# Two transformer layers with attention and mixture-of-experts over a batch

A Trainium2 kernel in raw Bass, and a series of changes to it. Each change is traced through the code, then its result is given.

The kernel gives each engine its own instruction stream and runs all five through a `Fori` over the batch. Order between engines comes only from semaphores: each `wait` helper asks for `it * per[name] + n`, where `PER` holds the increments that one pass makes. PSUM is divided into two ring pairs in banks 0 to 3, a value bank 4, two row-maximum banks 5 and 6, and a small bank 7, each claimed and freed by counts. The sync engine moves the split queries and keys `q3` and `k3` through the DRAM scratch `scr` into the stacks `qst` and `kst`. The scalar engine (ACT) loads `x`, runs the activations and stores `acc` to `out`, while the vector engine (DVE), the tensor engine (PE) and Pool do the rest of the arithmetic.

## The inputs

The reference program's inputs, by name, type and shape:

~~~text
L0_attn_x: float32 [16, 512, 128]
L0_attn_Wq: float32 [128, 128]
L0_attn_Wk: float32 [128, 128]
L0_attn_Wv: float32 [128, 128]
L0_attn_Wo: float32 [128, 128]
L0_attn_rel: float32 [16, 129]
L0_attn_ln_gamma: float32 [128]
L0_attn_ln_beta: float32 [128]
L0_ffn_norm1_w: float32 [128]
L0_ffn_norm2_w: float32 [128]
L0_ffn_Wq: float32 [128, 128]
L0_ffn_Wdkv: float32 [64, 128]
L0_ffn_Wuk: float32 [128, 64]
L0_ffn_Wuv: float32 [128, 64]
L0_ffn_Wo: float32 [128, 128]
L0_ffn_ln_g: float32 [64]
L0_ffn_ln_b: float32 [64]
L0_ffn_gate_w: float32 [4, 128]
L0_ffn_gate_b: float32 [4]
L0_ffn_W1: float32 [4, 512, 128]
L0_ffn_b1: float32 [4, 512]
L0_ffn_W2: float32 [4, 128, 512]
L0_ffn_b2: float32 [4, 128]
L1_attn_W1: float32 [256, 128]
L1_attn_b1: float32 [256]
L1_attn_W2: float32 [128, 256]
L1_attn_b2: float32 [128]
L1_attn_Wq: float32 [128, 128]
L1_attn_Wk: float32 [128, 128]
L1_attn_Wv: float32 [128, 128]
L1_attn_Wo: float32 [128, 128]
L1_ffn_gate_w: float32 [32, 128]
L1_ffn_gate_bias: float32 [32]
L1_ffn_w_gate: float32 [32, 64, 128]
L1_ffn_w_up: float32 [32, 64, 128]
L1_ffn_w_down: float32 [32, 128, 64]
L1_ffn_sh_gate: float32 [128, 128]
L1_ffn_sh_up: float32 [128, 128]
L1_ffn_sh_down: float32 [128, 128]
~~~

## The kernel

This version passes the check below. Parts that the changes do not touch are left out, as marked.

~~~python
import concourse.bass as bass
from concourse import mybir
from contextlib import ExitStack
import numpy as np
F32 = mybir.dt.float32
BF16 = mybir.dt.bfloat16
ALU = mybir.AluOpType
ACT = mybir.ActivationFunctionType
AX = mybir.AxisListType
T, D, H, DH = 512, 128, 16, 8
TT = T // 128
HID0, E0 = 2048, 4
E1, TOPK, GROUPS, TOPG = 32, 8, 8, 4
HT = HID0 // 128
MASKED = -1e30
CONSTANTS = [-0.5, 0.5, 1e-5, 1e-6, 1.0, -1.0, 1.0 / D]
RSQ8 = float(1.0 / np.sqrt(8.0))
UNITS = [(a, half) for a in range(3) for half in range(2)]
CAUSAL_STEPS = [[(0, 0)], [(1, 0), (3, 384)], [(2, 0)]]
FULL_STEPS = [[(k, 0)] for k in range(4)]
def steps_of(a):
    return FULL_STEPS if a == 2 else CAUSAL_STEPS
def first_query(a, kt):
    return 0 if a == 2 else 128 * kt
def step_width(a, s):
    return sum(T - first_query(a, kt) for kt, _ in steps_of(a)[s])
def max_items(u):
    return [("mx", u, hl, qt) for hl in range(8) for qt in range(TT)]
def exp_items(u):
    s_n = len(steps_of(UNITS[u][0]))
    out = []
    for n in range(2 * s_n):
        out += [("st", u, n // s_n, pair, n % s_n) for pair in range(2)]
        if n >= 2 and (n - 1) % s_n == 0:
            out.append(("fin", u, (n - 2) // s_n))
        if n >= 1:
            out.append(("pv", u, (n - 1) // s_n, (n - 1) % s_n))
    return out + [("pv", u, 1, s_n - 1), ("fin", u, 1)]
def merged(exps, maxes, lead):
    out, m = list(exps[:lead]), 0
    rest = exps[lead:]
    for n, item in enumerate(rest):
        out.append(item)
        upto = (n + 1) * len(maxes) // len(rest)
        out += maxes[m:upto]
        m = upto
    return out
SEGMENTS = [
# ... lines 49 to 57 left out
def uses_of(kinds, segments):
    return [i for k in segments for i in SEGMENTS[k] if i[0] in kinds]
RING = (["zT", "qk0", "v0", "q1", "k1", "v1"] + uses_of(["st"], range(5))
        + [("moe0", n) for n in range(HT // 2)] + ["hT", "hid", "met", "qk2", "v2"]
        + uses_of(["st"], range(5, 8)) + [("moe1", n) for n in range(HT + 1)])
ROWMAX = uses_of(["mx"], range(8)) + [("comb", n) for n in range(HT)]
SMALL = (["latT"] + uses_of(["fin", "mrow", "woT", "wo"], range(5)) + ["z2T", "gate0", "ohT", "y0"]
         + uses_of(["fin", "mrow", "woT", "wo"], range(5, 8)) + ["gate1", "combT", "y1"])
PVS = (uses_of(["pv"], range(5)), uses_of(["pv"], range(5, 8)))
PV = [("quad", u, g) for u in range(4) for g in range(2)] + ["down0"] \
    + [("quad", u, g) for u in (4, 5) for g in range(2)] + ["down1"]
PROBS = (uses_of(["st"], range(5)) + [("moe0", n) for n in range(HT // 2)]
         + uses_of(["st"], range(5, 8)) + [("moe1", n) for n in range(HT + 1)])
RI, MI, SI, PI, QI = ({k: n for n, k in enumerate(x)} for x in (RING, ROWMAX, SMALL, PV, PROBS))
PER = dict(
    ring_full=len(RING), ring_free0=2 * ((len(RING) + 1) // 2), ring_free1=2 * (len(RING) // 2),
    max_full=len(ROWMAX), max_free0=(len(ROWMAX) + 1) // 2, max_free1=len(ROWMAX) // 2,
    small_full=len(SMALL), small_free=len(SMALL), pv_full=len(PV), pv_free=len(PV),
    probs_used=len(PROBS), x_in=16, out_done=16, stats=3, rstd=4, xn=2, za=1, zb=1,
    hi=6, parts=6, scr_w=3 * 6 * 16, stk0=3 * 14 * 16, stk1=3 * 14 * 16, nmax0=3 * 64, nmax1=3 * 64,
    nmax_parts=6, roped=2, acc=2, ssq=2, z2=1, onehot=1, squares=1, vrow=1,
    logm=2, lns=1, metric=1, x0=1, comb=1, comb_hi=1, combS=1, silu=HT + 1, dve=55, pool=35,
)
def layers_kernel(nc, batches, x, out, w0, w1, w1k, w2, m0_up, m0_down, m0_b2, m0_gate, m1_gate_w,
                  m1_up_w, m1_down_w, m1_shared, m1_router, cols, rows, rel_t, rel_s, mask_t, mask_s,
                  causal_t, causal_s, rope_cos, rope_sin, eye, eye_b, pick0, pick1, ones2, zeros2, per):
    counted = {}
    scr = nc.dram_tensor("scratch_parts", (3, 2, H, 3, DH, T), BF16, kind="Internal").ap()
    ctx = ExitStack()
    with ctx:
        def sb(name, shape, dt=F32):
            return ctx.enter_context(nc.sbuf_tensor(name, shape, dt))
        W0 = sb("W0", [128, 4, 128])
        W1 = sb("W1", [128, 448])
        W1k = sb("W1k", [64, 3, 128])
        W2 = sb("W2", [128, 8, 128])
# ... lines 94 to 148 left out
        PS = ctx.enter_context(nc.psum_tensor("PS", [128, 8, T], F32))
        PVB, SMB = 4, 7
        SM = PS[:, SMB, :]
        SM_rows = SM.rearrange("p (t c) -> p t c", t=TT)
        PVT = PS[:, PVB, :]
        sem = {n: ctx.enter_context(nc.semaphore(n)) for n in PER}
        loads = ctx.enter_context(nc.semaphore("loads"))
        built = ctx.enter_context(nc.semaphore("built"))
        rel_in = ctx.enter_context(nc.semaphore("rel_in"))
        bias = ctx.enter_context(nc.semaphore("bias"))
# ... lines 159 to 166 left out
        LOADS = [(W0, w0), (W1, w1), (W1k, w1k), (W2, w2), (up0, m0_up), (down0, m0_down),
# ... lines 168 to 171 left out
        N_LOADS = 16 * (len(LOADS) + 9)
        def rows_of(t, n):
            return t[:, n * 128:(n + 1) * 128]
        def bank(res, key):
            return {"ring": lambda: 2 * (RI[key] % 2), "max": lambda: 5 + MI[key] % 2}[res]()
        def stack_ready(u):
            return f"stk{u % 2}", (u // 2 + 1) * 14 * 16
        def nmax_ready(u):
            return f"nmax{u % 2}", (u // 2 + 1) * 64
        def unfused(engine):
            n = 0 if engine is nc.vector else 1
            engine.tensor_tensor(spare[:, n:n + 1], const[:, 0, 0:1], const[:, 0, 0:1], ALU.mult)
        def stack_freed(u):
            return RI[("st", u - 2, 1, 1, len(steps_of(UNITS[u - 2][0])) - 1)] + 1 if u >= 2 else 0
        @block.sync
        def _(sp):
            for t, d in LOADS:
                sp.dma_start(t[:], d).then_inc(loads, 16)
            sp.wait_ge(built, 4)
            sp.dma_start(b2row[0:E0, :], m0_b2).then_inc(loads, 16)
            for s in range(2):
                for g in range(2):
                    sp.dma_start(kst[64 * g + 48:64 * g + 50, s], ones2).then_inc(loads, 16)
            for s in range(2):
                for g in range(2):
                    sp.dma_start(qst[64 * g + 48:64 * g + 50, s, g::2], zeros2).then_inc(loads, 16)
            tab = probs[:].rearrange("p a b t -> p (a b t)")
            sp.dma_start(tab, rel_t).then_inc(rel_in, 16)
            sp.dma_start(h1[:, 0, 0:256], mask_t).then_inc(rel_in, 16)
            sp.dma_start(h1[:, 1, 0:256], mask_s).then_inc(rel_in, 16)
            sp.wait_ge(bias, H + 5)
            sp.dma_start(tab, rel_s).then_inc(rel_in, 16)
            with sp.Fori(0, batches) as it:
                def wait(name, n):
                    sp.wait_ge(sem[name], it * per[name] + n)
                def store_parts(a):
                    wait("parts", 2 * a + 2)
                    for n, t in enumerate((q3, k3)):
                        for r in range(3):
                            sp.dma_start(scr[a, n, :, r], t[:, r, :]).then_inc(sem["scr_w"], 16)
                def load_stack(u):
                    a, hf = UNITS[u]
                    s = u % 2
                    name = sem[f"stk{s}"]
                    wait("ring_full", stack_freed(u))
                    for g in range(2):
                        sp.dma_start(qst[64 * g + 48:64 * g + 50, s, g::2], zeros2).then_inc(name, 16)
                    wait("scr_w", 96 * (a + 1))
                    for n, t in enumerate((qst, kst)):
                        src = scr[a, n, 8 * hf:8 * hf + 8].rearrange("(p g) r d t -> g (r d) p t", g=2)
                        for g in range(2):
                            dst = t[:, s, g::2] if n == 0 else t[:, s]
                            r0 = 64 * g
                            second, third = ((0, 16), (0, 8)) if n == 0 else ((8, 24), (16, 24))
                            sp.dma_start(dst[r0:r0 + 24], src[g]).then_inc(name, 16)
                            sp.dma_start(dst[r0 + 24:r0 + 40], src[g, second[0]:second[1]]).then_inc(name, 16)
                            sp.dma_start(dst[r0 + 40:r0 + 48], src[g, third[0]:third[1]]).then_inc(name, 16)
                def load_nmax(u):
                    s = u % 2
                    wait("small_free", SI[("mrow", u)] + 1)
                    for g in range(2):
                        for part in range(2):
                            sp.dma_start(qst[64 * g + 48 + part:64 * g + 49 + part, s, g::2],
                                         nmrow[8 * part + g:8 * part + 8:2, :]).then_inc(sem[f"nmax{s}"], 16)
                store_parts(0)
                load_stack(0)
                load_stack(1)
                store_parts(1)
                load_nmax(0)
                load_stack(2)
                load_nmax(1)
                load_stack(3)
                load_nmax(2)
                load_nmax(3)
                store_parts(2)
                load_stack(4)
                load_stack(5)
                load_nmax(4)
                load_nmax(5)
            sp.wait_ge(sem["scr_w"], batches * per["scr_w"])
        @block.tensor
        def _(pe):
            pe.wait_ge(loads, N_LOADS)
            pe.wait_ge(bias, 2 * H + 8)
            pe.wait_ge(built, 6)
            with pe.Fori(0, batches) as it:
                def wait(name, n):
                    pe.wait_ge(sem[name], it * per[name] + n)
                def claim_ring(key):
                    n = RI[key]
                    wait(f"ring_free{n % 2}", 2 * (n // 2))
                    return 2 * (n % 2)
                def claim_max(key):
                    n = MI[key]
                    wait(f"max_free{n % 2}", n // 2)
                    return 5 + n % 2
                def claim_small(key):
                    wait("small_free", SI[key])
                def drained(key):
                    n = RI[key]
                    wait(f"ring_free{n % 2}", 2 * (n // 2) + 2)
                def transposes(dst, src, n=TT, width=128):
                    for t in range(n):
                        mm = nc.tensor.transpose(dst[0:width, t * 128:(t + 1) * 128], src[:, t, :], ident[:])
                    return mm
                def by_rows(dst, lhs, rhs, width=128, k=128):
                    for t in range(TT):
                        mm = nc.tensor.matmul(dst[:, t * width:(t + 1) * width], rows_of(lhs, t)[0:k], rhs,
                                              start=True, stop=True)
                    return mm
# ... lines 282 to 284 left out
                wait("zb", 1)
                transposes(PS[:, b + 1, :], zb).then_inc(sem["ring_full"], 1)
                drained("zT")
                b = claim_ring("qk0")
                nc.tensor.matmul(PS[:, b, :], W0[:, 0, :], zaT, start=True, stop=True)
                nc.tensor.matmul(PS[:, b + 1, :], W0[:, 1, :], zaT, start=True, stop=True)\
                    .then_inc(sem["ring_full"], 1)
                b = claim_ring("v0")
                by_rows(PS[:, b + 1, :], zbT, W1[:, 256:320], width=64)
                by_rows(PS[:, b, :], zaT, W0[:, 2, :]).then_inc(sem["ring_full"], 1)
                b = claim_ring("q1")
                nc.tensor.matmul(PS[:, b, :], W1[:, 0:128], zbT, start=True, stop=True)
                nc.tensor.matmul(PS[:, b + 1, :], W1[:, 128:256], zbT, start=True, stop=True)\
                    .then_inc(sem["ring_full"], 1)
                claim_small("latT")
                drained("v0")
                for t in range(TT):
                    mm = nc.tensor.matmul(SM[0:64, t * 128:(t + 1) * 128], lat[:, t, :], ident[:], start=True, stop=True)
                mm.then_inc(sem["small_full"], 1)
                wait("small_free", SI["latT"] + 1)
                latT = rk
                b = claim_ring("k1")
                nc.tensor.matmul(PS[:, b, :], W1k[:, 0, :], latT[0:64], start=True, stop=True)
                nc.tensor.matmul(PS[:, b + 1, :], W1k[:, 1, :], latT[0:64], start=True, stop=True)\
                    .then_inc(sem["ring_full"], 1)
                b = claim_ring("v1")
                by_rows(PS[:, b, :], latT, W1k[:, 2, :], k=64).then_inc(sem["ring_full"], 1)
                def row_max(u, hl, qt):
                    a, hf = UNITS[u]
# ... lines 314 to 411 left out
                def down0_tiles(n):
                    drained(("moe0", n))
                    slot = QI[("moe0", n)] % 4
                    for i in range(2):
                        mm = nc.tensor.matmul(PVT, down0[:, 2 * n + i, :], probs[:, slot, i, :],
                                              start=False, stop=(2 * n + i == HT - 1))
                    mm.then_inc(sem["probs_used"], 1)
                wait("pv_free", PI["down0"])
                nc.tensor.matmul(PVT, b2row[:], ohT[:], start=True, stop=False)
                for n in range(HT // 2):
                    b = claim_ring(("moe0", n))
                    for i in range(2):
                        tile = 2 * n + i
                        nc.tensor.matmul(PS[:, b + i, :], sel0[:, tile // TT, :], penT[:], start=True, stop=False)
                        mm = nc.tensor.matmul(PS[:, b + i, :], up0[:, tile, :], z2T, start=False, stop=True)
                    mm.then_inc(sem["ring_full"], 1)
                    if n >= 1:
                        down0_tiles(n - 1)
                down0_tiles(HT // 2 - 1)
                wait("pv_free", PI["down0"] + 1)
                claim_small("y0")
                for t in range(TT):
# ... lines 434 to 438 left out
                wait("vrow", 1)
                transposes(PS[:, b + 1, :], zb).then_inc(sem["ring_full"], 1)
                drained("hT")
                hT, vT, hmT = zaT, zbT, t1
                b = claim_ring("hid")
                for i in range(2):
                    mm = nc.tensor.matmul(PS[:, b + i, :], W2[:, 4 + i, :], hmT, start=True, stop=True)
                mm.then_inc(sem["ring_full"], 1)
                drained("hid")
                b = claim_ring("met")
                for i in range(2):
                    mm = nc.tensor.matmul(PS[:, b, :], W2[:, 6 + i, :], h1[:, i, :], start=(i == 0), stop=(i == 1))
                mm.then_inc(sem["ring_full"], 1)
                b = claim_ring("qk2")
                nc.tensor.matmul(PS[:, b, :], W2[:, 0, :], vT, start=True, stop=True)
                nc.tensor.matmul(PS[:, b + 1, :], W2[:, 1, :], vT, start=True, stop=True)\
                    .then_inc(sem["ring_full"], 1)
                b = claim_ring("v2")
                by_rows(PS[:, b, :], vT, W2[:, 2, :]).then_inc(sem["ring_full"], 1)
                for seg in range(5, 8):
                    attend(SEGMENTS[seg])
# ... lines 460 to 467 left out
                def down1_tile(n):
                    drained(("moe1", n)) if n == HT else wait(f"max_free{MI[('comb', n)] % 2}",
                                                              MI[("comb", n)] // 2 + 1)
                    lhs = shared[:, 2, :] if n == HT else dw1[:, n, :]
                    nc.tensor.matmul(PVT, lhs, probs[:, QI[("moe1", n)] % 4, 0, :], start=(n == 0), stop=(n == HT))\
                        .then_inc(sem["probs_used"], 1)
                wait("pv_free", PI["down1"])
                for n in range(HT + 1):
                    b = claim_ring(("moe1", n))
                    gw, uw = (shared[:, 0, :], shared[:, 1, :]) if n == HT else (gw1[:, n, :], uw1[:, n, :])
                    nc.tensor.matmul(PS[:, b, :], gw, hT, start=True, stop=True)
                    nc.tensor.matmul(PS[:, b + 1, :], uw, hT, start=True, stop=True).then_inc(sem["ring_full"], 1)
                    if n < HT:
                        b = claim_max(("comb", n))
# ... lines 482 to 485 left out
                down1_tile(HT)
                wait("pv_free", PI["down1"] + 1)
                claim_small("y1")
                for t in range(TT):
                    mm = nc.tensor.transpose(SM[:, t * 128:(t + 1) * 128], rows_of(t2, t), ident[:])
                mm.then_inc(sem["small_full"], 1)
        @block.scalar
        def _(act):
            act.wait_ge(loads, N_LOADS)
            act.wait_ge(built, 6)
            tab = probs[:].rearrange("p a b t -> p (a b t)").rearrange("p (h c) -> p h c", h=H)
            act.wait_ge(bias, H)
            act.activation(biasT[:, 0], tab, ACT.Copy).then_inc(bias, 1)
            act.wait_ge(bias, 2 * H + 5)
            act.activation(biasS[:, 0], tab, ACT.Copy).then_inc(bias, 1)
            act.dma_start(xt[:], x[0].rearrange("(t p) c -> p t c", p=128)).then_inc(sem["x_in"], 16)
            with act.Fori(0, batches) as it:
                def wait(name, n):
                    act.wait_ge(sem[name], it * per[name] + n)
                def full(key):
                    wait("ring_full", RI[key] + 1)
                    return 2 * (RI[key] % 2), sem[f"ring_free{RI[key] % 2}"]
                def small(key):
                    wait("small_full", SI[key] + 1)
                def by_token(dst, src, scale):
                    for t in range(TT):
                        last = act.activation(dst[:, t, :], src[:, t, :], ACT.Copy, scale=scale[:, t:t + 1])
                    return last
                def v_columns(v):
                    return v[:].rearrange("p t h c -> p (t h) c")[:, :, 0:DH]
                def v_source(b):
                    return PS[:, b, :].rearrange("p (n d) -> p n d", d=DH)
                wait("rstd", 1)
                wait("xn", 1)
                by_token(za, xn, st[:, 4, :]).then_inc(sem["za"], 1)
                b, free = full("zT")
                act.activation(zaT, PS[:, b, :], ACT.Identity, scale=gamma, bias=beta).then_inc(free, 1)
                act.activation(zbT, PS[:, b + 1, :], ACT.Copy, scale=norm1).then_inc(free, 1)
                b, _ = full("qk0")
                wait("scr_w", 0)
                act.activation(q3[:, 0, :], PS[:, b, :], ACT.Copy, scale=RSQ8).then_inc(sem["hi"], 1)
                act.activation(k3[:, 2, :], PS[:, b + 1, :], ACT.Copy).then_inc(sem["hi"], 1)
                b, free = full("v0")
                act.activation(v_columns(va), v_source(b), ACT.Copy).then_inc(free, 1)
                small("latT")
                wait("parts", 2)
                act.activation(rk[0:64], SM[0:64], ACT.Identity, scale=ln_g[0:64], bias=ln_b[0:64])\
                    .then_inc(sem["small_free"], 1)
                wait("scr_w", 96)
                wait("roped", 1)
                act.activation(q3[:, 0, :], qf, ACT.Copy).then_inc(sem["hi"], 1)
                b, free = full("v1")
# ... lines 538 to 540 left out
                def attend(items):
                    for item in items:
                        kind, u = item[0], item[1]
                        if kind == "mrow":
# ... lines 545 to 547 left out
                            act.activation(nmrow[:], PS[0:16, SMB, :].bitcast(BF16)[:, 0:T], ACT.Copy)\
                                .then_inc(sem["small_free"], 1)
                        elif kind == "st":
                            a = UNITS[u][0]
                            n, w = QI[item], step_width(a, item[4])
                            wait("probs_used", max(n - 3, 0))
                            b, free = full(item)
                            act.activation(probs[:, n % 4, :, 0:w], PS[:, b:b + 2, 0:w], ACT.Exp,
                                           scale=1.0 if a == 0 else RSQ8).then_inc(free, 2)
                        elif kind == "pv" and item[3] == len(steps_of(UNITS[u][0])) - 1:
                            q = PI[("quad", u, item[2])]
                            if q >= 1 and ("quad", u, item[2]) != ("quad", 0, 0):
                                prev = PV[q - 1] if PV[q - 1] != "down0" else PV[q - 2]
                                wait("small_full", SI[("fin",) + prev[1:]] + 1)
                            wait("probs_used", QI[("st", u, item[2], 1, item[3])] + 1)
                            act.activation(oq[:], PVT, ACT.Copy).then_inc(sem["pv_free"], 1)
                        elif kind == "woT":
                            small(item)
                            act.activation(oT[:], SM, ACT.Copy).then_inc(sem["small_free"], 1)
                for seg in range(5):
                    attend(SEGMENTS[seg])
                wait("acc", 2)
                act.dma_start(xt[:], x[it + 1].rearrange("(t p) c -> p t c", p=128)).then_inc(sem["x_in"], 16)
                wait("small_free", SI[("wo", 1)] + 1)
                for t in range(TT):
                    last = act.activation(za[:, t, :], x2[:, t, :], ACT.Square, accum_out=st[:, 6, t:t + 1])
# ... lines 574 to 576 left out
                small("z2T")
                act.activation(zaT, SM, ACT.Copy, scale=norm2).then_inc(sem["small_free"], 1)
                for n in range(0, HT // 2, 2):
                    m = QI[("moe0", n)]
                    wait("probs_used", m - 3)
                    b, free = full(("moe0", n))
                    for i in range(2):
                        act.activation(probs[:, m % 4, i, :], PS[:, b + i, :], ACT.Relu, bias=b1e[2 * n + i])\
                            .then_inc(free, 1)
                wait("probs_used", QI[("moe0", HT // 2 - 1)] + 1)
                act.activation(t2, PVT, ACT.Copy).then_inc(sem["pv_free"], 1)
                wait("logm", 1)
                act.activation(st[:, 10, :], st[:, 9, :], ACT.Ln).then_inc(sem["lns"], 1)
# ... lines 590 to 598 left out
                b, _ = full("qk2")
                wait("scr_w", 192)
                act.activation(k3[:, 2, :], PS[:, b + 1, :], ACT.Copy).then_inc(sem["hi"], 1)
                wait("metric", 1)
# ... lines 603 to 605 left out
                for seg in range(5, 8):
                    attend(SEGMENTS[seg])
                wait("small_free", SI[("wo", 2)] + 1)
                for t in range(TT):
                    last = act.activation(zb[:, t, 1:], za[:, t, 1:], ACT.Square, accum_out=st[:, 6, t:t + 1])
                last.then_inc(sem["ssq"], 1)
                small("gate1")
                act.activation(lg[:, 0].rearrange("p t e -> p (t e)"), SM[:, 0:TT * E1], ACT.Exp, scale=-1.0)\
                    .then_inc(sem["small_free"], 1)
                small("combT")
                act.activation(combS[0:E1], SM[0:E1], ACT.Copy).then_inc(sem["comb_hi"], 1)
                for n in range(HT + 1):
# ... lines 618 to 621 left out
                    act.activation((rq, rk)[n % 2], PS[:, b, :], ACT.Silu).then_inc(sem["silu"], 1)
                wait("probs_used", QI[("moe1", HT)] + 1)
                act.activation(t2, PVT, ACT.Copy).then_inc(sem["pv_free"], 1)
                wait("small_free", SI["y1"] + 1)
                act.dma_start(out[it].rearrange("(t p) c -> p t c", p=128), acc[:]).then_inc(sem["out_done"], 16)
            act.wait_ge(sem["out_done"], batches * 16)
            act.wait_ge(sem["x_in"], batches * 16 + 16)
        @block.vector
        def _(dve):
# ... lines 631 to 640 left out
                dve.tensor_tensor(tab, tab, parts[:, 0], ALU.subtract).then_inc(bias, 1)
                dve.wait_ge(bias, base + H + 2)
                if n == 0:
                    dve.tensor_copy(parts[:, 1], tab).then_inc(bias, 1)
                    dve.wait_ge(bias, base + H + 3)
                    dve.tensor_tensor(parts[:, 2], tab, parts[:, 1], ALU.subtract).then_inc(bias, 2)
                    dve.wait_ge(bias, base + H + 5)
                else:
                    dve.tensor_copy(parts[:, 1], tab).then_inc(bias, 1)
                    dve.wait_ge(bias, base + H + 3)
            with dve.Fori(0, batches) as it:
                def wait(name, n):
                    dve.wait_ge(sem[name], it * per[name] + n)
                def step(instruction):
                    count[0] += 1
                    instruction.then_inc(sem["dve"], 1)
                    wait("dve", count[0])
                def full(key):
                    wait("ring_full", RI[key] + 1)
                    return 2 * (RI[key] % 2), sem[f"ring_free{RI[key] % 2}"]
                def small(key):
                    wait("small_full", SI[key] + 1)
                def statistics(src, width=128):
                    for t in range(TT):
                        last = dve.bn_stats(bst[:, t, :], src[:, t, 0:width])
                    step(last)
                    unfused(nc.vector)
                    for t in range(TT):
                        last = dve.bn_aggr(mv[:, t, :], bst[:, t, :])
                    last.then_inc(sem["stats"], 1)
                def normalise(dst, src, rstd):
                    for t in range(TT):
                        last = dve.tensor_scalar(dst[:, t, :], src[:, t, :], mv[:, t, 0:1], rstd[:, t:t + 1],
                                                 ALU.subtract, ALU.mult)
                    return last
# ... lines 676 to 696 left out
                def attend(items):
                    for item in items:
# ... lines 699 to 712 left out
                        elif kind == "fin":
# ... lines 714 to 717 left out
                            dve.tensor_tensor(otok[:, :, c0:c0 + 32].rearrange("p t (j d) -> p t j d", d=DH),
                                              ps[:, :, :, 0:DH], rcp[:].unsqueeze(3).broadcast_to((128, TT, 4, DH)),
                                              ALU.mult).then_inc(sem["small_free"], 1)
                        elif kind == "wo":
                            small(item)
                            if u == 0:
                                wait("acc", 1)
                                dve.tensor_tensor(acc[:], acc[:], SM_rows, ALU.add).then_inc(sem["small_free"], 1)
                            elif u == 1:
                                dve.tensor_tensor(x2[:], xn[:], SM_rows, ALU.add).then_inc(sem["small_free"], 1)
                            else:
                                step(dve.tensor_scalar(za[:], SM_rows, 0.1, 8.0, ALU.mult, ALU.min))
                                dve.tensor_scalar(za[:], za[:], -8.0, None, ALU.max).then_inc(sem["small_free"], 1)
                for seg in range(5):
                    attend(SEGMENTS[seg])
# ... lines 733 to 829 left out
                wait("comb_hi", 1)
                dve.tensor_tensor(rq[0:E1], SM[0:E1], combS[0:E1], ALU.subtract).then_inc(sem["small_free"], 1)
                wait("small_free", SI["combT"] + 1)
                dve.tensor_copy(combS[32:64], rq[0:E1])
                step(dve.tensor_copy(k3[0:E1, 0, :], rq[0:E1]))
                dve.tensor_tensor(combS[64:96], rq[0:E1], k3[0:E1, 0, :], ALU.subtract).then_inc(sem["combS"], 1)
                for n in range(HT + 1):
# ... lines 837 to 840 left out
                    if n < HT:
# ... lines 842 to 845 left out
                        wait("max_full", c + 1)
                        wait("probs_used", m - 3)
                        dve.tensor_tensor(probs[:, m % 4, 0, :], s, PS[:, 5 + c % 2, :], ALU.mult)\
                            .then_inc(sem[f"max_free{c % 2}"], 1)
                    else:
                        wait("probs_used", m - 3)
                        dve.tensor_tensor(probs[:, m % 4, 0, :], s, PS[:, b + 1, :], ALU.mult).then_inc(free, 2)
                small("y1")
                dve.tensor_tensor(acc[:], acc[:], SM_rows, ALU.add).then_inc(sem["small_free"], 1)
            counted["dve"] = count[0]
        @block.gpsimd
        def _(pool):
# ... lines 858 to 863 left out
            last.then_inc(built, 1)
            for t in (va, vb):
                pool.memset(t[:], 0.0)
            pool.memset(ohT[:], 0.0)
            pool.memset(penT[:], 0.0)
            pool.memset(combS[:], 0.0)
            pool.memset(st[:], 0.0).then_inc(built, 1)
            pool.wait_ge(built, 5)
            for t in (va, vb):
                last = pool.memset(t[:].rearrange("p t h c -> p (t h) c")[:, :, DH:DH + 1], 1.0)
            last.then_inc(built, 1)
            pool.wait_ge(built, 6)
            with pool.Fori(0, batches) as it:
                def wait(name, n):
                    pool.wait_ge(sem[name], it * per[name] + n)
                def step(instruction):
                    count[0] += 1
                    instruction.then_inc(sem["pool"], 1)
                    wait("pool", count[0])
                def with_constant(dst, src, op, c):
                    return pool.tensor_tensor(dst, src, const[:, CONSTANTS.index(c), :], op)
                def add(dst, src, c):
                    return with_constant(dst, src, ALU.add, c)
                def at_least(dst, src, c):
                    unfused(nc.gpsimd)
                    return pool.tensor_scalar(dst, src, c, None, ALU.max)
                def power(dst, src, c):
                    return with_constant(dst, src, ALU.pow, c)
                def parts(dst, mid, lo, rest):
                    unfused(nc.gpsimd)
                    step(pool.tensor_copy(dst[:, mid, :], rest))
                    pool.tensor_tensor(dst[:, lo, :], rest, dst[:, mid, :], ALU.subtract)\
                        .then_inc(sem["parts"], 1)
                S = [st[:, n, :] for n in range(16)]
# ... lines 898 to 900 left out
                step(pool.tensor_tensor(S[2], S[0], S[0], ALU.mult))
                step(pool.tensor_tensor(S[3], S[2], mv[:, :, 1], ALU.mult))
                step(add(S[4], S[3], 1e-5))
                step(power(S[4], S[4], -0.5))
                step(add(S[2], S[3], 1e-6))
                power(S[2], S[2], -0.5).then_inc(sem["rstd"], 1)
                wait("rstd", 1)
                wait("xn", 1)
                unfused(nc.gpsimd)
                for t in range(TT):
                    last = pool.tensor_scalar(zb[:, t, :], xn[:, t, :], S[2][:, t:t + 1], None, ALU.mult)
                last.then_inc(sem["zb"], 1)
                wait("out_done", 0)
                pool.tensor_tensor(acc[:], xt[:], xn[:], ALU.add).then_inc(sem["acc"], 1)
                qk0 = RI["qk0"]
                wait(f"ring_free{qk0 % 2}", 2 * (qk0 // 2) + 2)
                parts(q3, 1, 2, rq)
                parts(k3, 1, 0, rk)
                wait("stats", 2)
                step(add(S[5], mv[:, :, 1], 1e-5))
                power(S[5], S[5], -0.5).then_inc(sem["rstd"], 1)
                for n, (key, full, first, p3, mid, lo) in enumerate((("q1", qf, 0, q3, 1, 2), ("k1", kf, 2, k3, 1, 0))):
                    r = RI[key]
                    wait(f"ring_free{r % 2}", 2 * (r // 2) + 2)
                    pool.tensor_tensor(full, t1, t2, ALU.add).then_inc(sem["roped"], 1)
                for n, (full, first, p3, mid, lo) in enumerate(((qf, 0, q3, 1, 2), (kf, 2, k3, 1, 0))):
                    wait("hi", 3 + n)
                    step(pool.tensor_tensor(full, full, p3[:, first, :], ALU.subtract))
                    parts(p3, mid, lo, full)
                wait("small_free", SI[("wo", 1)] + 1)
                pool.tensor_tensor(acc[:], acc[:], x2[:], ALU.add).then_inc(sem["acc"], 1)
                wait("ssq", 1)
                step(with_constant(S[7], S[6], ALU.mult, 1.0 / D))
# ... lines 934 to 954 left out
                wait("lns", 1)
                at_least(S[11], S[10], 1e-3).then_inc(sem["logm"], 1)
                r = RI["qk2"]
                wait(f"ring_free{r % 2}", 2 * (r // 2) + 2)
                parts(k3, 1, 0, rk)
                wait("hi", 6)
                step(pool.tensor_tensor(qf, qf, q3[:, 0, :], ALU.subtract))
                parts(q3, 1, 2, qf)
                wait("ssq", 2)
                step(add(S[9], S[6], 1.0))
                step(add(S[9], S[9], 1e-6))
                power(S[9], S[9], 0.5).then_inc(sem["x0"], 1)
            counted["pool"] = count[0]
    return counted
def _host(x):
    import ml_dtypes
    f, bf = np.float32, ml_dtypes.bfloat16
    con = np.ascontiguousarray
    i = {k: np.asarray(v) for k, v in x.items()}
    t = lambda w: w.T
    swap = np.array([h * DH + (d + DH // 2) % DH for h in range(H) for d in range(DH)])
    pad = lambda v, n=128: np.concatenate([v, np.zeros(n - v.shape[0], f)])
    mq = t(i["L0_ffn_Wq"])
    uk = t(i["L0_ffn_Wuk"])
    stack = lambda *w: con(np.stack(w, 1))
    tiles = lambda w: con(w.reshape(-1, 128, w.shape[-1]).transpose(1, 0, 2))
    w2 = t(i["L1_attn_W2"])
    w1 = t(i["L1_attn_W1"])
    rel = i["L0_attn_rel"]
# ... lines 984 to 1010 left out
    return dict(
# ... lines 1012 to 1031 left out
        rope_cos=con(np.tile(np.concatenate([cos, cos]), (H, 1))),
        rope_sin=con(np.tile(np.concatenate([-sin, sin]), (H, 1))),
# ... lines 1034 to 1036 left out
def kernel(**inputs):
    from concourse import bacc as _bacc
    from concourse.bass_utils import run_bass_kernel_spmd as _run
    nc = _bacc.Bacc("TRN2", target_bir_lowering=False, num_devices=1)
    arrays = _host(inputs)
    b = arrays["x"].shape[0] - 1
    args = {n: nc.dram_tensor(f"in_{n}", a.shape, mybir.dt.from_np(a.dtype), kind="ExternalInput").ap()
            for n, a in arrays.items()}
    out = nc.dram_tensor("out_0", (b, T, D), F32, kind="ExternalOutput").ap()
    layers_kernel(nc, b, out=out, per=PER, **args)
    r = _run(nc, [{f"in_{n}": a for n, a in arrays.items()}], core_ids=[0])
    return r.results[0]["out_0"]
~~~

## The check

Each version is built for the chip and then run in the instruction-level simulator with its race detector on. The run must end, and the outputs must be finite and agree with the reference within bounds. A version can fail by a data race (a PSUM bank conflict among them), a semaphore race, a deadlock, NaN or inf, wrong values, a read of memory that it has not written, or a refusal by the build. The simulator fills memory that was never written with NaN and refuses most reads of bytes that still belong to an earlier tile.

## Change 1, to the kernel above

~~~diff
--- before.py
+++ after.py
@@ -78,6 +78,8 @@
     nmax_parts=6, roped=2, acc=2, ssq=2, z2=1, onehot=1, squares=1, vrow=1,
     logm=2, lns=1, metric=1, x0=1, comb=1, comb_hi=1, combS=1, silu=HT + 1, dve=55, pool=35,
 )
+PRIMED = ("ring_full", "ring_free0", "ring_free1", "max_free0", "max_free1", "small_free", "pv_free",
+          "probs_used")
 def layers_kernel(nc, batches, x, out, w0, w1, w1k, w2, m0_up, m0_down, m0_b2, m0_gate, m1_gate_w,
                   m1_up_w, m1_down_w, m1_shared, m1_router, cols, rows, rel_t, rel_s, mask_t, mask_s,
                   causal_t, causal_s, rope_cos, rope_sin, eye, eye_b, pick0, pick1, ones2, zeros2, per):
@@ -203,7 +205,7 @@
             sp.dma_start(tab, rel_s).then_inc(rel_in, 16)
             with sp.Fori(0, batches) as it:
                 def wait(name, n):
-                    sp.wait_ge(sem[name], it * per[name] + n)
+                    sp.wait_ge(sem[name], it * per[name] + n + (name in PRIMED))
                 def store_parts(a):
                     wait("parts", 2 * a + 2)
                     for n, t in enumerate((q3, k3)):
@@ -256,7 +258,7 @@
             pe.wait_ge(built, 6)
             with pe.Fori(0, batches) as it:
                 def wait(name, n):
-                    pe.wait_ge(sem[name], it * per[name] + n)
+                    pe.wait_ge(sem[name], it * per[name] + n + (name in PRIMED))
                 def claim_ring(key):
                     n = RI[key]
                     wait(f"ring_free{n % 2}", 2 * (n // 2))
@@ -501,7 +503,7 @@
             act.dma_start(xt[:], x[0].rearrange("(t p) c -> p t c", p=128)).then_inc(sem["x_in"], 16)
             with act.Fori(0, batches) as it:
                 def wait(name, n):
-                    act.wait_ge(sem[name], it * per[name] + n)
+                    act.wait_ge(sem[name], it * per[name] + n + (name in PRIMED))
                 def full(key):
                     wait("ring_full", RI[key] + 1)
                     return 2 * (RI[key] % 2), sem[f"ring_free{RI[key] % 2}"]
@@ -650,7 +652,7 @@
                     dve.wait_ge(bias, base + H + 3)
             with dve.Fori(0, batches) as it:
                 def wait(name, n):
-                    dve.wait_ge(sem[name], it * per[name] + n)
+                    dve.wait_ge(sem[name], it * per[name] + n + (name in PRIMED))
                 def step(instruction):
                     count[0] += 1
                     instruction.then_inc(sem["dve"], 1)
@@ -873,9 +875,11 @@
                 last = pool.memset(t[:].rearrange("p t h c -> p (t h) c")[:, :, DH:DH + 1], 1.0)
             last.then_inc(built, 1)
             pool.wait_ge(built, 6)
+            for name in PRIMED:
+                pool.sem_inc(sem[name], 1)
             with pool.Fori(0, batches) as it:
                 def wait(name, n):
-                    pool.wait_ge(sem[name], it * per[name] + n)
+                    pool.wait_ge(sem[name], it * per[name] + n + (name in PRIMED))
                 def step(instruction):
                     count[0] += 1
                     instruction.then_inc(sem["pool"], 1)
@@ -910,7 +914,6 @@
                 for t in range(TT):
                     last = pool.tensor_scalar(zb[:, t, :], xn[:, t, :], S[2][:, t:t + 1], None, ALU.mult)
                 last.then_inc(sem["zb"], 1)
-                wait("out_done", 0)
                 pool.tensor_tensor(acc[:], xt[:], xn[:], ALU.add).then_inc(sem["acc"], 1)
                 qk0 = RI["qk0"]
                 wait(f"ring_free{qk0 % 2}", 2 * (qk0 // 2) + 2)
@@ -964,11 +967,11 @@
                 step(add(S[9], S[6], 1.0))
                 step(add(S[9], S[9], 1e-6))
                 power(S[9], S[9], 0.5).then_inc(sem["x0"], 1)
+                wait("out_done", 16)
             counted["pool"] = count[0]
     return counted
 def _host(x):
-    import ml_dtypes
-    f, bf = np.float32, ml_dtypes.bfloat16
+    f, bf = np.float32, mybir.dt.np(BF16)
     con = np.ascontiguousarray
     i = {k: np.asarray(v) for k, v in x.items()}
     t = lambda w: w.T
~~~

This change raises eight `PRIMED` semaphores by one before the loops, adds one to waits made through the `wait` helpers, and moves Pool's `out_done` wait to the end of its body. Two things are to be checked: whether every wait on a `PRIMED` semaphore counts the extra one exactly once, and whether Pool's `acc` write follows the previous pass's store under the moved wait.

`pool.sem_inc(sem[name], 1)` stands ahead of Pool's `Fori`, so each of the eight semaphores gains 1 in the whole run, not 1 per pass. All five helpers add `(name in PRIMED)`, and `claim_ring`, `claim_max`, `claim_small`, `drained`, `full` and `small` go through them. The printed bare waits on `sem` name only `scr_w`, `out_done` and `x_in`, which are not primed. Value and threshold move by the same 1, so each wait passes at the same in-loop increment. A wait with `n` = 0 in pass 0 needs only Pool's increment. That comes after `built` reaches 6, and the helpers exist only inside the loops, so no primed wait holds it up.

ACT's store of `acc` adds 16 to `out_done`. At the end of pass `it` Pool waits for 16·`it` + 16, and its `tensor_tensor` on `acc` in the next pass stands behind that wait. In pass 0 no store precedes the write. Pool's last increment, `x0`, stands before the wait, so the store needs nothing that the wait holds back, and no circle forms.

Verdict: it passes the check.

Result: the version passed the check.

## Change 2, on top of change 1

~~~diff
--- before.py
+++ after.py
@@ -524,7 +524,6 @@
                 act.activation(zaT, PS[:, b, :], ACT.Identity, scale=gamma, bias=beta).then_inc(free, 1)
                 act.activation(zbT, PS[:, b + 1, :], ACT.Copy, scale=norm1).then_inc(free, 1)
                 b, _ = full("qk0")
-                wait("scr_w", 0)
                 act.activation(q3[:, 0, :], PS[:, b, :], ACT.Copy, scale=RSQ8).then_inc(sem["hi"], 1)
                 act.activation(k3[:, 2, :], PS[:, b + 1, :], ACT.Copy).then_inc(sem["hi"], 1)
                 b, free = full("v0")
~~~

This change removes the scalar engine's `wait("scr_w", 0)` before its first writes of `q3` and `k3` in each pass. Two things are to be checked: whether those writes are ordered after the previous pass's `store_parts(2)` has read both buffers, and whether Pool's `parts` writes to their other rows after `qk0` are ordered after the same reads.

`store_parts(2)` issues 2 × 3 DMAs of 16, taking `scr_w` from 192 to 288 within a pass. `UNITS[5]` is (2, 1), so `load_stack(5)` waits for 96 × 3 = 288 before it issues its 12 reads of `scr`. `stack_ready(5)` is `stk1` at 672, the count under which unit 5's scores use that stack. PE's `y1` transposes follow `attend` for segments 5 to 7. They raise `small_full`, DVE's `small("y1")` takes it, and DVE's addition raises `small_free`. ACT ends the pass behind `wait("small_free", SI["y1"] + 1)`, so its next `q3` and `k3` writes follow the finished reads.

`RI["qk0"]` is 1, so Pool waits on `ring_free1` for 2, plus the primed 1. ACT drops its handle with `b, _ = full("qk0")`. By the Trainium skill, page "PSUM — Partial Sum Buffer", VectorE and ScalarE are the engines that read PSUM, so DVE makes those increments. DVE's previous pass ended behind `small("y1")`, so Pool's writes to rows 1 and 2 of `q3` and rows 1 and 0 of `k3` also follow the reads.

Verdict: it passes the check.

Result: the version passed the check.

## Change 3, to the kernel above

~~~diff
--- before.py
+++ after.py
@@ -522,7 +522,6 @@
                 act.activation(zaT, PS[:, b, :], ACT.Identity, scale=gamma, bias=beta).then_inc(free, 1)
                 act.activation(zbT, PS[:, b + 1, :], ACT.Copy, scale=norm1).then_inc(free, 1)
                 b, _ = full("qk0")
-                wait("scr_w", 0)
                 act.activation(q3[:, 0, :], PS[:, b, :], ACT.Copy, scale=RSQ8).then_inc(sem["hi"], 1)
                 act.activation(k3[:, 2, :], PS[:, b + 1, :], ACT.Copy).then_inc(sem["hi"], 1)
                 b, free = full("v0")
~~~

This change deletes `wait("scr_w", 0)` from the scalar engine's path between `full("qk0")` and the first writes of `q3` and `k3`. Two things are to be checked: whether the chain from `load_stack(5)` through `small_free` for `y1` orders those writes after the `store_parts(2)` reads, and whether Pool's following `parts` writes to `q3` and `k3` have the same order.

The deleted line asked for 288·`it`, all the `scr_w` increments of earlier passes. SP asks for the same total inside each pass: `load_stack(5)` has `a` = 2 and calls `wait("scr_w", 96 * (a + 1))`, which is 288, before its DMAs from `scr`. Units 1, 3 and 5 each add 14 × 16 = 224 to `stk1`, and `stack_ready(5)` names the sum, 672. `stack_freed` marks the `st` matmuls as users of a stack, and PE runs unit 5's before its `y1` transposes. Those raise `small_full`. DVE passes `small("y1")`, adds into `acc` and raises `small_free`, and ACT waits for that count before it stores `acc`. ACT's writes of `q3[:, 0, :]` and `k3[:, 2, :]` come in its next pass, behind that wait.

Pool's `parts(q3, 1, 2, rq)` and `parts(k3, 1, 0, rk)` stand behind `ring_free1` at 2, the drain of `qk0`. ACT discards its free handle there, so DVE gives both increments. DVE enters any pass but the first only after its own `small("y1")`, which already carries the 288.

Verdict: it passes the check.

Result: the version passed the check.

## Change 4, on top of change 2

~~~diff
--- before.py
+++ after.py
@@ -966,11 +966,11 @@
                 step(add(S[9], S[6], 1.0))
                 step(add(S[9], S[9], 1e-6))
                 power(S[9], S[9], 0.5).then_inc(sem["x0"], 1)
-                wait("out_done", 16)
             counted["pool"] = count[0]
     return counted
 def _host(x):
-    f, bf = np.float32, mybir.dt.np(BF16)
+    import ml_dtypes
+    f, bf = np.float32, ml_dtypes.bfloat16
     con = np.ascontiguousarray
     i = {k: np.asarray(v) for k, v in x.items()}
     t = lambda w: w.T
~~~

This change drops Pool's `wait("out_done", 16)` at the end of each pass and takes the host's bfloat16 type from `ml_dtypes` again. Two things are to be checked: whether Pool's next write of `acc` comes after the DMA to `out` has finished reading it, and whether the next pass's writes of `q3` and `k3` come after the `store_parts(2)` reads.

The version it starts from has one wait on `out_done` inside a loop, Pool's `wait("out_done", 16)`, and this diff deletes it. What stays is `act.wait_ge(sem["out_done"], batches * 16)` behind ACT's loop. Pool's body now ends with the `power` that raises `x0`, and the next pass reaches `acc` after `rstd`, which Pool raises itself, and `xn`.

DVE's `y1` addition raises `small_free`. That releases ACT to issue the store of `acc`, and DVE goes on to its next pass without waiting for the store. Pool then gets `xn` and runs `pool.tensor_tensor(acc[:], xt[:], xn[:], ALU.add)`, while the DMA may still be reading the old sums. Issue on ACT's queue is not completion, and no engine in the loop sees the 16 increments, so this is a data race.

For `q3` and `k3`, `load_stack(5)` waits for `scr_w` at 288. Unit 5's scores need that stack, and PE's `y1` transposes follow them. DVE and ACT cross the `y1` counts before the next pass, so that order holds. The type swap orders nothing.

Verdict: it fails with a data race.

Result: the version failed with a data race.

~~~text
RaceCondition: Single-core race (core 0)
WRITE(acc) without proper synchronization with prior op READ(acc) that updates out_done to 16, but this WRITE only waited on out_done >= 0. The prior op is SDMA packets on HWDGE queue of Activation (qActDynamicHW) engines 0,1,2,3,4,5,6,7,8,9,10,11,12,13,14,15 (#2 on engine 0).
Prior Instruction I-3546 : ACT DMACopy out=[dt.float32@out_0_set:R[Activation_tmp_3544][[128, 128], [16384, 4], [1, 128]], R64[Activation_bcreg1_lo:Activation_bcreg1_hi]] in=[dt.float32@acc_set:[[512, 128], [128, 4], [1, 128]], R64[Activation_bcreg1_lo:Activation_bcreg1_hi]] queue=qActDynamicHW mode=Copy oob_is_err=True cce_op=AluOpType.bypass single_packet=False ant_dge_precooked=True  update:S[out_done]+=16
[cut]
~~~
